# A change to a kernel

A Trainium2 kernel in raw Bass. Each change is traced through the code before it is run; then its result is given, and at the end why.

## The inputs

From the reference program:

~~~python
kernel_name = 'mk_flamingo_gated_d1_seqx_r4_a47b34'
~~~

The reference program's inputs, by name, type and shape:

~~~text
x: float32 [8, 100, 256]
ctx_1024: float32 [8, 361, 256]
g_xattn: float32 [1]
g_ffn: float32 [1]
L0_xattn_wq_w: float32 [256, 256]
L0_xattn_wk_w: float32 [256, 256]
L0_xattn_wv_w: float32 [256, 256]
L0_xattn_dense_w: float32 [256, 256]
L0_xattn_wq_b: float32 [256]
L0_xattn_wk_b: float32 [256]
L0_xattn_wv_b: float32 [256]
L0_xattn_dense_b: float32 [256]
L0_ffn_w1: float32 [1024, 256]
L0_ffn_b1: float32 [1024]
L0_ffn_w2: float32 [256, 1024]
L0_ffn_b2: float32 [256]
~~~

## The kernel

This version passes the check below.

~~~python
from contextlib import ExitStack
import numpy as np
import concourse.bass as bass
from concourse import mybir
F32 = mybir.dt.float32
BF16 = mybir.dt.bfloat16
I32 = mybir.dt.int32
ALU = mybir.AluOpType
ACT = mybir.ActivationFunctionType
AX_X = mybir.AxisListType.X
NB, LQ, D = 8, 100, 256
LK, NH, DH = 361, 16, 16
F = 1024
P = 128
CH = D // P
FCH = F // P
KEYS = [121, 120, 120]
KOFF = [0, 121, 241]
NC = len(KEYS)
G = 4
UNITS = (NH // G) * NC
KQ = LK + LQ
EPS = 1e-5
SCALE = DH ** -0.5
TWO_ONES = float(np.array([0x3F803F80], np.uint32).view(np.float32)[0])
ROUND = 1.5 * 2.0 ** 23
QMAX = 127.0
TERMS = [(0, 0), (0, 1), (0, 2), (1, 0), (1, 1), (2, 0)]
TR = len(TERMS) * DH
STACKS = sum(1 if k == q else 2 for k, q in TERMS)
MR = 2
class Batch:
    def __init__(self, pair, odd):
        self.pair, self.odd = pair, odd
        self.n = 2 * pair + odd
    def plus(self, d):
        return Batch(self.pair + (self.odd + d) // 2, (self.odd + d) % 2)
def head_of(s):
    return (s % 2) * (NH // 2) + s // 2
def build(nc, x, ctxT, wT, w1T, w2T, cols, rows, out):
    ctx = ExitStack()
    with ctx:
        def sb(name, shape, dt=F32):
            return ctx.enter_context(nc.sbuf_tensor(name, shape, dt))
        def pb(name, shape, dt=F32):
            return ctx.enter_context(nc.psum_tensor(name, shape, dt))
        def sem(name):
            return ctx.enter_context(nc.semaphore(name))
        def pair(name):
            return [sem(f"{name}{n}") for n in range(2)]
        x_sb = sb("x_sb", [LQ, NB, D])
        xb = sb("xb", [LQ, NB, D])
        x1 = sb("x1", [LQ, 2, D])
        ctx_sb = sb("ctx_sb", [P, 2, CH, LK])
        w_sb = sb("w_sb", [P, 4, CH, D])
        w1_sb = sb("w1_sb", [P, CH, F])
        w2_sb = sb("w2_sb", [P, FCH, D])
        w1q = sb("w1q", [P, CH, F], BF16)
        w2q = sb("w2q", [P, FCH, D], BF16)
        col_sb = sb("col_sb", [P, 2, CH])
        row_sb = sb("row_sb", [P, 3 * D + F + 2])
        bv = row_sb[:, 0:D]
        bd = row_sb[:, D:2 * D]
        b2 = row_sb[:, 2 * D:3 * D]
        b1 = row_sb[:, 3 * D:3 * D + F]
        gates = row_sb[:, 3 * D + F:3 * D + F + 2]
        tg = sb("tg", [P, 2])
        bdg = sb("bdg", [P, D])
        b2g = sb("b2g", [P, D])
        ident = sb("ident", [P, P])
        identb = sb("identb", [P, P], BF16)
        ones = sb("ones", [P, P])
        bst = sb("bst", [LQ, NB, 6])
        mv = sb("mv", [LQ, NB, 2])
        ve = sb("ve", [LQ, NB])
        rstd = sb("rstd", [LQ, NB])
        nt = sb("nt", [LQ, 3, NB])
        xn = sb("xn", [LQ, D])
        xnT = sb("xnT", [P, CH, LQ])
        kqf = sb("kqf", [P, CH, KQ])
        res = sb("res", [P, CH, KQ])
        parts = sb("parts", [P, 3, CH, KQ], BF16)
        stk_flat = sb("stk", [TR + MR, 2 * NH * KQ], BF16)
        stk = stk_flat[:, :].rearrange("r (o h k) -> r o h k", o=2, h=NH)
        mx = sb("mx", [LQ, NH])
        nm = sb("nm", [LQ, MR, NH], BF16)
        nmT = sb("nmT", [MR * NH, LQ], BF16)
        va = sb("va", [KEYS[0], 2, NC, NH, 32])
        pr = sb("pr", [KEYS[0], 3, G * LQ])
        raw = sb("raw", [P, NH // G, LQ])
        rden = sb("rden", [LQ, NH])
        cn = sb("cn", [LQ, D])
        cnT = sb("cnT", [P, CH, LQ])
        wsum = sb("wsum", [P, 2])
        wmean = sb("wmean", [P, 2])
        wscale = sb("wscale", [P, 2])
        wdeq = sb("wdeq", [P, 2])
        wjunk = sb("wjunk", [P, CH * F])
        wt = sb("wt", [P, 2, CH * F])
        bstf = sb("bstf", [LQ, 6])
        mvf = sb("mvf", [LQ, 2])
        big = sb("big", [LQ, 2])
        vin = sb("vin", [LQ, 2])
        rs = sb("rs", [LQ, 2])
        ntf = sb("ntf", [LQ, 2, 2])
        am = sb("am", [LQ, 2])
        inv = sb("inv", [LQ, 2])
        fq = sb("fq", [LQ, 2])
        dq = sb("dq", [LQ, 2])
        ss = sb("ss", [LQ, 1])
        xc = sb("xc", [LQ, D])
        xq = sb("xq", [LQ, D])
        q1 = sb("q1", [LQ, D], BF16)
        q1T = sb("q1T", [P, CH, LQ], BF16)
        hb = sb("hb", [LQ, F])
        hg = sb("hg", [LQ, F])
        junk = sb("junk", [LQ, F])
        hq = sb("hq", [LQ, F])
        q2 = sb("q2", [LQ, F], BF16)
        q2T = sb("q2T", [P, FCH, LQ], BF16)
        xb2 = sb("xb2", [LQ, 2, D])
        yo = sb("yo", [LQ, 2, D])
        ps_t = pb("ps_t", [P, 3, 512])
        ps_s = pb("ps_s", [P, 2, 512])
        ps_o = pb("ps_o", [P, 512])
        ps_m = [pb(f"ps_m{n}", [P, 512]) for n in range(2)]
        s_x = sem("s_x")
        s_w = sem("s_w")
        s_col = sem("s_col")
        s_row = sem("s_row")
        s_w1 = sem("s_w1")
        s_w2 = sem("s_w2")
        ctx_loaded = pair("ctx_loaded")
        consts = sem("consts")
        passed = sem("passed")
        x_stats = sem("x_stats")
        w_bounded = sem("w_bounded")
        ident_made = sem("ident_made")
        tanh_done = sem("tanh_done")
        bias_gated = sem("bias_gated")
        xb_done = sem("xb_done")
        dve = sem("dve")
        pool = sem("pool")
        act_own = sem("act_own")
        xn_ready = sem("xn_ready")
        xnT_ready = sem("xnT_ready")
        kv_done = sem("kv_done")
        kq_out = sem("kq_out")
        p0_done = sem("p0_done")
        r1_done = sem("r1_done")
        p1_done = sem("p1_done")
        p2_done = sem("p2_done")
        stacked = pair("stacked")
        max_loaded = pair("max_loaded")
        v_ready = sem("v_ready")
        s_full = sem("s_full")
        s_read = sem("s_read")
        nm_ready = sem("nm_ready")
        t_full = sem("t_full")
        exp_done = sem("exp_done")
        pv_done = sem("pv_done")
        raw_done = sem("raw_done")
        cn_ready = sem("cn_ready")
        cnT_ready = sem("cnT_ready")
        full = pair("full")
        free = pair("free")
        w_abs = sem("w_abs")
        w_sum = sem("w_sum")
        w_scaled = sem("w_scaled")
        w_ternary = sem("w_ternary")
        mean_ready = sem("mean_ready")
        factors = sem("factors")
        q1_ready = sem("q1_ready")
        g_done = sem("g_done")
        sq_done = sem("sq_done")
        hq_ready = sem("hq_ready")
        q2_ready = sem("q2_ready")
        y_ready = sem("y_ready")
        out_done = pair("out_done")
        class Step:
            def __init__(self, b, base=0, more=0):
                n = b.n if isinstance(b.n, int) else None
                self.b = b
                self.kqv = n is None or n + 2 < NB
                self.maxs = n is None or -1 <= n < NB - 1
                self.attn = n is None or 0 <= n < NB
                self.up = n is None or 0 <= n - 1 < NB
                self.down = n is None or 0 <= n - 2 < NB
                kqv, up, down, maxs, attn = self.kqv, self.up, self.down, self.maxs, self.attn
                self.names = [name for name, there in [
                    ("K0", kqv), ("K1", kqv), ("xT", kqv), ("Q", kqv), ("V01", maxs), ("mT", maxs), ("q1T", up),
                    ("rawT", attn), ("V2", maxs), ("h0", up), ("cnT", attn), ("h1", up), ("q2T", down),
                    ("dense", attn), ("y", down)] if there]
                self.base, self.more = base, more
            def bank(self, name):
                return (self.base + self.names.index(name)) % 2
            def before(self, name):
                return (self.base + self.names.index(name)) // 2 + self.more
        starts, at = {}, 0
        for b in range(-2, NB + 2):
            starts[b] = at
            at += len(Step(Batch(b // 2, b % 2)).names)
        PAIRS = range(1, NB // 2 - 1)
        PER = starts[2 * PAIRS[0] + 2] - starts[2 * PAIRS[0]]
        assert PER % 2 == 0 and all(starts[2 * p + 2] - starts[2 * p] == PER for p in PAIRS)
        def number_of(n):
            return Step(Batch(n // 2, n % 2), starts[n])
        def steps(eng, one, own=None, links=0):
            for n in range(-2, 2 * PAIRS[0]):
                one(number_of(n))
            with eng.Fori(PAIRS[0], PAIRS[-1] + 1) as i:
                if own:
                    own[1][0] = (i - PAIRS[0]) * links
                    before = own[0][0]
                for odd in range(2):
                    one(Step(Batch(i, odd), starts[2 * PAIRS[0] + odd] - PER * PAIRS[0], PER // 2 * i))
                assert not own or own[0][0] - before == links, own[0][0] - before
            if own:
                own[1][0] = links * (len(PAIRS) - 1)
            for n in range(2 * (PAIRS[-1] + 1), NB + 2):
                one(number_of(n))
        def wait(eng, s, value):
            if not (isinstance(value, int) and value <= 0):
                eng.wait_ge(s, value)
        def take(eng, st, name):
            wait(eng, free[st.bank(name)], st.before(name))
            return ps_m[st.bank(name)]
        def given(eng, st, name):
            eng.wait_ge(full[st.bank(name)], st.before(name) + 1)
            return ps_m[st.bank(name)]
        block = ctx.enter_context(nc.Block())
        @block.sync
        def _(sp):
            sp.dma_start(w_sb[:, :, :, :], wT).then_inc(s_w, 16)
            sp.dma_start(ctx_sb[:, 0], ctxT[0]).then_inc(ctx_loaded[0], 16)
            sp.dma_start(x_sb[:, :, :], x.rearrange("b q d -> q b d")).then_inc(s_x, 16)
            sp.dma_start(col_sb[:, :, :], cols).then_inc(s_col, 16)
            sp.dma_start(row_sb[:, :], rows.partition_broadcast(P)).then_inc(s_row, 16)
            sp.dma_start(ctx_sb[:, 1], ctxT[1]).then_inc(ctx_loaded[1], 16)
            sp.dma_start(w1_sb[:, :, :], w1T).then_inc(s_w1, 16)
            sp.dma_start(w2_sb[:, :, :], w2T).then_inc(s_w2, 16)
            def stack(b, part, count):
                sp.wait_ge((p0_done, p1_done, p2_done)[part], count)
                for t, (kp, qp) in enumerate(TERMS):
                    to = stk[t * DH:(t + 1) * DH, b.odd]
                    if kp == qp == part:
                        sp.dma_start(to, parts[:, part, :, :]).then_inc(stacked[b.odd], 16)
                    elif kp == part:
                        sp.dma_start(to[:, :, 0:LK], parts[:, part, :, 0:LK]).then_inc(stacked[b.odd], 16)
                    elif qp == part:
                        sp.dma_start(to[:, :, LK:KQ], parts[:, part, :, LK:KQ]).then_inc(stacked[b.odd], 16)
            def maxima(b, st):
                sp.wait_ge(free[st.bank("mT")], st.before("mT") + 1)
                sp.dma_start(stk[TR:TR + MR, b.odd, :, LK:KQ], nmT[:, :]).then_inc(max_loaded[b.odd], 16)
            def step(st):
                b = st.b
                made = b.n + 3
                if st.kqv:
                    if not (isinstance(b.n, int) and b.n < 0):
                        sp.wait_ge(t_full, UNITS * (b.n + 1))
                        sp.sem_inc(passed, 1)
                    stack(b.plus(2), 0, made)
                if st.maxs:
                    maxima(b.plus(1), st)
                if st.kqv:
                    stack(b.plus(2), 1, made)
                    stack(b.plus(2), 2, made)
                if st.down:
                    sp.wait_ge(y_ready, b.n - 1)
                    sp.dma_start(out[bass.ds(b.n - 2, 1)].rearrange("o q d -> (o q) d"), yo[:, b.odd]
                                 ).then_inc(out_done[b.odd], 16)
            steps(sp, step)
            for odd in range(2):
                sp.wait_ge(out_done[odd], 16 * (NB // 2))
        @block.gpsimd
        def _(gp):
            n, turns = [0], [0]
            def reach(s, value):
                gp.wait_ge(s, value)
                if not isinstance(value, int):
                    gp.sem_inc(passed, 1)
            def link(ins):
                n[0] += 1
                ins.then_inc(pool, 1)
                reach(pool, n[0] + turns[0])
            link(nc.gpsimd.memset(ident[:, :], 0.0))
            link(nc.gpsimd.affine_select(out=ident[:, :], in_=ident[:, :], compare_op=ALU.not_equal, fill=1.0,
                                         base=0, pattern=[[-1, P]], channel_multiplier=1))
            nc.gpsimd.tensor_copy(identb[:, :], ident[:, :]).then_inc(ident_made, 1)
            nc.gpsimd.memset(ones[:, :], 1.0).then_inc(ident_made, 1)
            gp.wait_ge(ident_made, 2)
            nc.gpsimd.memset(stk_flat[TR:TR + MR, :].bitcast(F32), TWO_ONES).then_inc(consts, 1)
            gp.wait_ge(consts, 1)
            nc.gpsimd.memset(va[:, :, :, :, DH:32], 1.0).then_inc(consts, 1)
            gp.wait_ge(consts, 2)
            def residue(b, part):
                if part == 1:
                    gp.wait_ge(p0_done, b.n + 1)
                    nc.gpsimd.tensor_tensor(res[:, :, :], kqf[:, :, :], parts[:, 0], ALU.subtract).then_inc(r1_done, 1)
                else:
                    gp.wait_ge(p1_done, b.n + 1)
                    nc.gpsimd.tensor_tensor(parts[:, 2], res[:, :, :], parts[:, 1], ALU.subtract).then_inc(p2_done, 1)
            def ternary(k, w, wq, n, last):
                if not last:
                    gp.wait_ge(w_scaled, 1)
                    nc.gpsimd.tensor_scalar(wt[:, k], w, wscale[:, k:k + 1], ROUND, ALU.mult, ALU.add).then_inc(w_ternary, 1)
                else:
                    gp.wait_ge(w_bounded, k + 1)
                    nc.gpsimd.tensor_scalar(wq, wt[:, k], 1.0, -ROUND, ALU.mult, ALU.add).then_inc(w_ternary, 1)
            def up(b):
                reach(mean_ready, b.n + 1)
                link(nc.gpsimd.tensor_tensor(xb2[:, b.odd], x1[:, b.odd], b2g[0:LQ, :], ALU.add))
                reach(factors, b.n + 1)
                link(nc.gpsimd.tensor_scalar(xq[:, :], xc[:, :], fq[:, 0:1], ROUND, ALU.mult, ALU.add))
                nc.gpsimd.tensor_scalar(q1[:, :], xq[:, :], 1.0, -ROUND, ALU.mult, ALU.add).then_inc(q1_ready, 1)
            def down(b):
                reach(hq_ready, b.n + 1)
                nc.gpsimd.tensor_scalar(q2[:, :], hq[:, :], 1.0, -ROUND, ALU.mult, ALU.add).then_inc(q2_ready, 1)
            def step(st):
                b = st.b
                if st.kqv:
                    residue(b.plus(2), 1)
                    residue(b.plus(2), 2)
                if st.up:
                    up(b.plus(-1))
                if st.down:
                    down(b.plus(-2))
                if isinstance(b.n, int) and b.n == -1:
                    gp.wait_ge(bias_gated, 1)
                    nc.gpsimd.tensor_tensor(xb[:, :, :], x_sb[:, :, :], bdg[0:LQ, None, :].to_broadcast([LQ, NB, D]),
                                            ALU.add).then_inc(xb_done, 1)
                if isinstance(b.n, int) and b.n in (-1, 0):
                    for k, w, wq in ((0, w1_sb, w1q), (1, w2_sb, w2q)):
                        ternary(k, w[:, :, :].rearrange("p c f -> p (c f)"), wq[:, :, :].rearrange("p c f -> p (c f)"),
                                CH * F, b.n == 0)
            steps(gp, step, (n, turns), links=2 * 2)
        @block.scalar
        def _(act):
            act.sem_inc(exp_done, 3)
            act.sem_inc(raw_done, 1)
            act.wait_ge(s_row, 16)
            nc.scalar.activation(tg[:, :], gates, ACT.Tanh).then_inc(tanh_done, 1)
            def k_evict(b, st, c):
                ps = given(act, st, f"K{c}")
                if c == 0:
                    wait(act, r1_done, b.n)
                nc.scalar.activation(kqf[:, c, 0:LK], ps[:, 0:LK], ACT.Identity,
                                     bias=col_sb[:, 0, c:c + 1]).then_inc(free[st.bank(f"K{c}")], 1)
            def q_evict(b, st):
                ps = given(act, st, "Q")
                nc.scalar.activation(kqf[:, 0, LK:KQ], ps[:, 0:LQ], ACT.Identity, bias=col_sb[:, 1, 0:1])
                nc.scalar.activation(kqf[:, 1, LK:KQ], ps[:, LQ:2 * LQ], ACT.Identity,
                                     bias=col_sb[:, 1, 1:2]).then_inc(free[st.bank("Q")], 1)
            def xT_evict(b, st):
                ps = given(act, st, "xT")
                nc.scalar.activation(xnT[:, :, :], ps[:, 0:CH * LQ].rearrange("p (c q) -> p c q", c=CH),
                                     ACT.Copy).then_inc(free[st.bank("xT")], 1)
            def exps(b, u):
                c = u % NC
                act.wait_ge(t_full, UNITS * b.n + u + 1)
                act.wait_ge(pv_done, UNITS * b.n + u + 1)
                nc.scalar.activation(pr[0:KEYS[c], u % 3, :], ps_t[0:KEYS[c], u % 3, 0:G * LQ], ACT.Exp,
                                     scale=SCALE).then_inc(exp_done, 1)
            def magnitudes(k, w, n):
                wait(act, w_abs, k)
                nc.scalar.activation(wjunk[:, 0:n], w, ACT.Abs, accum_out=wsum[:, k:k + 1]).then_inc(w_abs, 1)
            def q1T_evict(st):
                ps = given(act, st, "q1T").bitcast(BF16)
                nc.scalar.activation(q1T[:, :, :], ps[:, 0:CH * LQ].rearrange("p (c q) -> p c q", c=CH),
                                     ACT.Copy).then_inc(free[st.bank("q1T")], 1)
            def gelu(b, st):
                act.wait_ge(free[st.bank("h0")], st.before("h0") + 1)
                act.wait_ge(free[st.bank("h1")], st.before("h1") + 1)
                nc.scalar.activation(hg[:, :], hb[:, :], ACT.Gelu).then_inc(g_done, 1)
                act.wait_ge(g_done, b.n + 1)
                nc.scalar.activation(junk[:, :], hg[:, :], ACT.Square, accum_out=ss[:, :]).then_inc(sq_done, 1)
            def to_steps(b):
                act.wait_ge(factors, b.n + 2)
                nc.scalar.activation(hq[:, :], hg[:, :], ACT.Copy, scale=fq[:, 1:2], bias=ROUND).then_inc(hq_ready, 1)
            def q2T_evict(st):
                ps = given(act, st, "q2T").bitcast(BF16)
                nc.scalar.activation(q2T[:, :, :], ps[:, 0:FCH * LQ].rearrange("p (c q) -> p c q", c=FCH),
                                     ACT.Copy).then_inc(free[st.bank("q2T")], 1)
            def step(st):
                b = st.b
                for u in range(UNITS):
                    if st.attn:
                        exps(b, u)
                    if st.attn and st.kqv and u == 0:
                        act.dma_start(ctx_sb[:, b.odd], ctxT[bass.ds(b.n + 2, 1)].rearrange("o p c k -> p (o c) k")
                                      ).then_inc(ctx_loaded[b.odd], 16)
                    if st.kqv and u in (4, 5):
                        k_evict(b.plus(2), st, u - 4)
                    if st.kqv and u == 5:
                        xT_evict(b.plus(2), st)
                    if st.kqv and u == 6:
                        q_evict(b.plus(2), st)
                if st.attn:
                    act.wait_ge(pv_done, 3 + UNITS * (b.n + 1))
                    nc.scalar.activation(raw[:, :, :], ps_o[:, 0:NH // G * LQ].rearrange("p (g q) -> p g q", q=LQ),
                                         ACT.Copy).then_inc(raw_done, 1)
                if st.up:
                    q1T_evict(st)
                if st.down:
                    to_steps(b.plus(-2))
                if st.attn:
                    ps = given(act, st, "cnT")
                    nc.scalar.activation(cnT[:, :, :], ps[:, 0:CH * LQ].rearrange("p (c q) -> p c q", c=CH),
                                         ACT.Copy).then_inc(free[st.bank("cnT")], 1)
                if st.down:
                    q2T_evict(st)
                if st.up:
                    gelu(b.plus(-1), st)
                if isinstance(b.n, int) and b.n == -1:
                    act.wait_ge(s_w1, 16)
                    magnitudes(0, w1_sb[:, :, :].rearrange("p c f -> p (c f)"), CH * F)
                    act.wait_ge(s_w2, 16)
                    magnitudes(1, w2_sb[:, :, :].rearrange("p c f -> p (c f)"), FCH * D)
            act.wait_ge(s_col, 16)
            steps(act, step)
        @block.vector
        def _(dv):
            n = [0]
            turns = [0]
            def link(ins, between=None):
                n[0] += 1
                ins.then_inc(dve, 1)
                if between:
                    between()
                dv.wait_ge(dve, n[0] + turns[0])
            V = nc.vector
            def rsqrt(y, v, t0, t1, between=None):
                link(V.tensor_scalar(t0.bitcast(I32), v.bitcast(I32), 1, None, ALU.logical_shift_right), between)
                link(V.tensor_scalar(y.bitcast(I32), t0.bitcast(I32), -1, 0x5F3759DF, ALU.mult, ALU.add), between)
                for _ in range(3):
                    link(V.scalar_tensor_tensor(out=t0, in0=y, scalar=-0.5, in1=v, op0=ALU.mult, op1=ALU.mult), between)
                    link(V.tensor_tensor(t1, t0, y, ALU.mult), between)
                    link(V.scalar_tensor_tensor(out=y, in0=t1, scalar=1.5, in1=y, op0=ALU.add, op1=ALU.mult), between)
            dv.wait_ge(s_x, 16)
            for b in range(NB):
                V.bn_stats(bst[:, b, :], x_sb[:, b, :]).then_inc(x_stats, 1)
            for b in range(NB):
                dv.wait_ge(x_stats, b + 1)
                last = V.bn_aggr(mv[:, b, :], bst[:, b, :])
            link(last)
            link(V.tensor_scalar(ve[:, :], mv[:, :, 1], EPS, None, ALU.add))
            rsqrt(rstd[:, :], ve[:, :], nt[:, 0, :], nt[:, 1, :])
            P0_AT, P1_AT = 9, 15
            def norm(b):
                at_ = bass.ds(b.n, 1)
                V.tensor_scalar(xn[:, :], x_sb[:, at_, :].rearrange("q o d -> q (o d)"),
                                mv[:, at_, 0], rstd[:, at_], ALU.subtract, ALU.mult).then_inc(xn_ready, 1)
            def maxes(b, lo, hi):
                for s in range(lo, hi):
                    dv.wait_ge(s_full, NH * b.n + s + 1)
                    V.reduce_max(mx[:, s:s + 1], ps_s[0:LQ, s % 2, 0:LK], AX_X).then_inc(s_read, 1)
            def minus_max(b):
                dv.wait_ge(s_read, NH * (b.n + 1))
                link(V.tensor_scalar(nm[:, 0, :], mx[:, :], -1.0, None, ALU.mult))
                V.scalar_tensor_tensor(out=nm[:, 1, :], in0=mx[:, :], scalar=-1.0, in1=nm[:, 0, :],
                                       op0=ALU.mult, op1=ALU.subtract).then_inc(nm_ready, 1)
            def mT_evict(b, st):
                ps = given(dv, st, "mT")
                before = b.plus(-1)
                if not (isinstance(b.n, int) and b.n == 0):
                    dv.wait_ge(max_loaded[before.odd], 16 * (before.pair + 1))
                V.tensor_copy(nmT[:, :], ps.bitcast(BF16)[0:MR * NH, 0:LQ]).then_inc(free[st.bank("mT")], 1)
            def part0(b, st):
                dv.wait_ge(free[st.bank("Q")], st.before("Q") + 1)
                dv.wait_ge(free[1 - st.bank("Q")], st.before("K1") + 1)
                before = b.plus(-1)
                if not (isinstance(b.n, int) and b.n == 0):
                    dv.wait_ge(stacked[before.odd], 16 * STACKS * (before.pair + 1))
                V.tensor_copy(parts[:, 0], kqf[:, :, :]).then_inc(p0_done, 1)
            def part1(b):
                dv.wait_ge(r1_done, b.n + 1)
                V.tensor_copy(parts[:, 1], res[:, :, :]).then_inc(p1_done, 1)
            def values(b, st, name):
                ps = given(dv, st, name)
                chunks = (0, 1) if name == "V01" else (2,)
                if not isinstance(b.n, int) or b.n >= 2:
                    dv.wait_ge(pv_done, 3 + UNITS * (b.n - 1))
                for c in chunks:
                    last = V.tensor_tensor(
                        va[0:KEYS[c], b.odd, c, :, 0:DH],
                        ps[0:KEYS[c], (c % 2) * D:(c % 2) * D + D].rearrange("k (h d) -> k h d", d=DH),
                        bv[0:KEYS[c], :].rearrange("k (h d) -> k h d", d=DH), ALU.add)
                last.then_inc(free[st.bank(name)], 1)
            def normalize(b, st):
                ps = given(dv, st, "rawT")[0:LQ, :].rearrange("q (s e) -> q s e", e=32)
                link(V.reciprocal(rden[:, :], ps[:, :, DH]))
                V.tensor_tensor(cn[:, :].rearrange("q (s d) -> q s d", d=DH), ps[:, :, 0:DH],
                                rden[:, :, None].to_broadcast([LQ, NH, DH]), ALU.mult).then_inc(free[st.bank("rawT")], 1)
            def residual(b, st):
                ps = given(dv, st, "dense")
                V.scalar_tensor_tensor(out=x1[:, b.odd], in0=ps[0:LQ, 0:D], scalar=tg[0:LQ, 0:1],
                                       in1=xb[:, bass.ds(b.n, 1), :].rearrange("q o d -> q (o d)"),
                                       op0=ALU.mult, op1=ALU.add).then_inc(free[st.bank("dense")], 1)
                dv.wait_ge(free[st.bank("dense")], st.before("dense") + 1)
            def up_stats(b, between):
                V.bn_stats(bstf[:, :], x1[:, b.odd]).then_inc(dve, 1)
                n[0] += 1
                between()
                dv.wait_ge(dve, n[0] + turns[0])
                dv.sem_inc(passed, 1)
                V.bn_aggr(mvf[:, :], bstf[:, :]).then_inc(mean_ready, 1)
                between()
                dv.wait_ge(mean_ready, b.n + 1)
                link(V.tensor_scalar(xc[:, :], x1[:, b.odd], mvf[:, 0:1], None, ALU.subtract), between)
                V.reduce_max(big[:, 0:1], xc[:, :], AX_X, apply_absolute_value=True)
                link(V.tensor_scalar(vin[:, 0:1], mvf[:, 1:2], 1.0 + EPS, EPS * EPS, ALU.mult, ALU.add), between)
            def down_stats(b, between):
                dv.wait_ge(sq_done, b.n + 1)
                V.reduce_max(big[:, 1:2], hg[:, :], AX_X, apply_absolute_value=True)
                link(V.tensor_scalar(vin[:, 1:2], ss[:, :], 1.0 / F, EPS, ALU.mult, ALU.add), between)
            def scales(up, down, between):
                o = slice(0 if up else 1, 2 if down else 1)
                rsqrt(rs[:, o], vin[:, o], ntf[:, 0, o], ntf[:, 1, o], between)
                link(V.tensor_tensor(am[:, o], big[:, o], rs[:, o], ALU.mult), between)
                link(V.tensor_scalar(am[:, o], am[:, o], 1e-5, None, ALU.max), between)
                link(V.reciprocal(inv[:, o], am[:, o]), between)
                V.scalar_tensor_tensor(out=dq[:, o], in0=am[:, o], scalar=1.0 / QMAX, in1=wdeq[0:LQ, o],
                                       op0=ALU.mult, op1=ALU.mult)
                V.scalar_tensor_tensor(out=fq[:, o], in0=inv[:, o], scalar=QMAX, in1=rs[:, o],
                                       op0=ALU.mult, op1=ALU.mult).then_inc(factors, 1)
            def hidden(st, half):
                ps = given(dv, st, f"h{half}")
                at_ = slice(half * (F // 2), (half + 1) * (F // 2))
                V.scalar_tensor_tensor(out=hb[:, at_], in0=ps[0:LQ, :], scalar=dq[:, 0:1], in1=b1[0:LQ, at_],
                                       op0=ALU.mult, op1=ALU.add).then_inc(free[st.bank(f"h{half}")], 1)
            def result(b, st):
                ps = given(dv, st, "y")
                if not isinstance(b.n, int) or b.n >= 2:
                    dv.wait_ge(out_done[b.odd], 16 * b.pair)
                V.scalar_tensor_tensor(out=yo[:, b.odd], in0=ps[0:LQ, 0:D], scalar=dq[:, 1:2], in1=xb2[:, b.odd],
                                       op0=ALU.mult, op1=ALU.add).then_inc(free[st.bank("y")], 1)
                dv.wait_ge(free[st.bank("y")], st.before("y") + 1)
                dv.sem_inc(y_ready, 1)
            def step(st):
                b, place = st.b, [0]
                def between():
                    at_ = place[0]
                    place[0] += 1
                    if at_ == P0_AT:
                        if st.kqv:
                            part0(b.plus(2), st)
                    elif at_ == P1_AT:
                        if st.kqv:
                            part1(b.plus(2))
                    elif st.maxs and at_ < NH + 2:
                        s = at_ - (at_ > P0_AT) - (at_ > P1_AT)
                        maxes(b.plus(1), s, s + 1)
                if st.kqv:
                    norm(b.plus(2))
                if st.down:
                    down_stats(b.plus(-2), between)
                if st.up:
                    up_stats(b.plus(-1), between)
                if st.up or st.down:
                    scales(st.up, st.down, between)
                while place[0] < NH + 2:
                    between()
                if st.maxs:
                    minus_max(b.plus(1))
                    values(b.plus(1), st, "V01")
                    mT_evict(b.plus(1), st)
                if st.attn:
                    normalize(b, st)
                if st.maxs:
                    values(b.plus(1), st, "V2")
                if st.up:
                    hidden(st, 0)
                    hidden(st, 1)
                if st.attn:
                    residual(b, st)
                if st.down:
                    result(b.plus(-2), st)
                if isinstance(b.n, int) and b.n == 0:
                    for k in range(2):
                        dv.wait_ge(w_ternary, k + 1)
                        V.tensor_scalar(wt[:, k], wt[:, k], ROUND + 1.0, ROUND - 1.0, ALU.min, ALU.max).then_inc(w_bounded, 1)
                if isinstance(b.n, int) and b.n == -2:
                    dv.wait_ge(s_row, 16)
                    dv.wait_ge(tanh_done, 1)
                    V.tensor_scalar(bdg[:, :], bd, tg[:, 0:1], None, ALU.mult).then_inc(bias_gated, 1)
                    V.tensor_scalar(b2g[:, :], b2, tg[:, 1:2], None, ALU.mult).then_inc(bias_gated, 1)
                if isinstance(b.n, int) and b.n == -1:
                    dv.wait_ge(w_sum, 1)
                    link(V.tensor_scalar(wmean[:, :], ps_o[:, 0:2], 1.0 / (F * D), 1e-5, ALU.mult, ALU.max))
                    link(V.tensor_copy(wdeq[:, 0:1], wmean[:, 0:1]))
                    link(V.tensor_tensor(wdeq[:, 1:2], wmean[:, 1:2], tg[:, 1:2], ALU.mult))
                    V.reciprocal(wscale[:, :], wmean[:, :]).then_inc(w_scaled, 1)
                    dv.wait_ge(xb_done, 1)
            dv.wait_ge(s_row, 16)
            dv.wait_ge(consts, 2)
            steps(dv, step, (n, turns), links=2 * 20)
        @block.tensor
        def _(pe):
            MM = nc.tensor.matmul
            pe.sem_inc(pv_done, 3)
            def xT(b, st):
                ps = take(pe, st, "xT")
                pe.wait_ge(xn_ready, b.n + 1)
                for c in range(CH):
                    last = nc.tensor.transpose(ps[:, c * LQ:(c + 1) * LQ], xn[:, c * P:(c + 1) * P], ident[0:LQ, 0:LQ])
                last.then_inc(full[st.bank("xT")], 1)
            def keys(b, st, half):
                ps = take(pe, st, f"K{half}")
                if half == 0:
                    pe.wait_ge(ctx_loaded[b.odd], 16 * (b.pair + 1))
                for c in range(CH):
                    last = MM(ps[:, 0:LK], w_sb[:, 1, c, half * P:(half + 1) * P], ctx_sb[:, b.odd, c, :],
                              start=(c == 0), stop=(c == CH - 1))
                last.then_inc(full[st.bank(f"K{half}")], 1)
            def queries(b, st):
                ps = take(pe, st, "Q")
                pe.wait_ge(free[st.bank("xT")], st.before("xT") + 1)
                for half in range(CH):
                    for c in range(CH):
                        last = MM(ps[:, half * LQ:(half + 1) * LQ], w_sb[:, 0, c, half * P:(half + 1) * P],
                                  xnT[:, c, :], start=(c == 0), stop=(c == CH - 1))
                last.then_inc(full[st.bank("Q")], 1)
            def values(b, st, name):
                ps = take(pe, st, name)
                for k in ((0, 1) if name == "V01" else (2,)):
                    at_ = (k % 2) * D
                    for c in range(CH):
                        last = MM(ps[0:KEYS[k], at_:at_ + D], ctx_sb[:, b.odd, c, KOFF[k]:KOFF[k] + KEYS[k]],
                                  w_sb[:, 2, c, :], start=(c == 0), stop=(c == CH - 1))
                last.then_inc(full[st.bank(name)], 1)
            def scores_q(b, lo, hi):
                for s in range(lo, hi):
                    if s == 0:
                        pe.wait_ge(stacked[b.odd], 16 * STACKS * (b.pair + 1))
                    wait(pe, s_read, NH * b.n + s - 1)
                    MM(ps_s[0:LQ, s % 2, 0:LK], stk[0:TR, b.odd, s, LK:KQ], stk[0:TR, b.odd, s, 0:LK],
                       start=True, stop=True).then_inc(s_full, 1)
            def mT(b, st):
                ps = take(pe, st, "mT")
                pe.wait_ge(nm_ready, b.n + 1)
                nc.tensor.transpose(ps.bitcast(BF16)[0:MR * NH, 0:LQ], nm[:, :, :].rearrange("q m s -> q (m s)"),
                                    identb[0:LQ, 0:LQ]).then_inc(full[st.bank("mT")], 1)
            def scores_k(b, u):
                g, c = u // NC, u % NC
                if u == 0:
                    pe.wait_ge(max_loaded[b.odd], 16 * (b.pair + 1))
                pe.wait_ge(exp_done, UNITS * b.n + u + 1)
                for j in range(G):
                    s = g * G + j
                    last = MM(ps_t[0:KEYS[c], u % 3, j * LQ:(j + 1) * LQ],
                              stk[:, b.odd, s, KOFF[c]:KOFF[c] + KEYS[c]], stk[:, b.odd, s, LK:KQ],
                              start=True, stop=True)
                last.then_inc(t_full, 1)
            def mix(b, u):
                g, c = u // NC, u % NC
                if u == 0:
                    pe.wait_ge(raw_done, b.n + 1)
                    if isinstance(b.n, int) and b.n == 0:
                        pe.wait_ge(w_scaled, 1)
                pe.wait_ge(exp_done, 3 + UNITS * b.n + u + 1)
                for j in range(G):
                    last = MM(ps_o[32 * j:32 * j + 32, g * LQ:(g + 1) * LQ], va[0:KEYS[c], b.odd, c, g * G + j, :],
                              pr[0:KEYS[c], u % 3, j * LQ:(j + 1) * LQ], start=(c == 0), stop=(c == NC - 1))
                last.then_inc(pv_done, 1)
            def rawT(b, st):
                ps = take(pe, st, "rawT")
                pe.wait_ge(raw_done, b.n + 2)
                for g in range(NH // G):
                    last = nc.tensor.transpose(ps[0:LQ, g * P:(g + 1) * P], raw[:, g, :], ident[:, :])
                last.then_inc(full[st.bank("rawT")], 1)
            def cnT_(b, st):
                ps = take(pe, st, "cnT")
                pe.wait_ge(free[st.bank("rawT")], st.before("rawT") + 1)
                for c in range(CH):
                    last = nc.tensor.transpose(ps[:, c * LQ:(c + 1) * LQ], cn[:, c * P:(c + 1) * P], ident[0:LQ, 0:LQ])
                last.then_inc(full[st.bank("cnT")], 1)
            def dense(b, st):
                ps = take(pe, st, "dense")
                pe.wait_ge(free[st.bank("cnT")], st.before("cnT") + 1)
                for c in range(CH):
                    last = MM(ps[0:LQ, 0:D], cnT[:, c, :], w_sb[:, 3, c, :], start=(c == 0), stop=(c == CH - 1))
                last.then_inc(full[st.bank("dense")], 1)
            def up_T(b, st):
                ps = take(pe, st, "q1T").bitcast(BF16)
                pe.wait_ge(q1_ready, b.n + 1)
                for c in range(CH):
                    last = nc.tensor.transpose(ps[:, c * LQ:(c + 1) * LQ], q1[:, c * P:(c + 1) * P], identb[0:LQ, 0:LQ])
                last.then_inc(full[st.bank("q1T")], 1)
            def up_mm(b, st, half):
                ps = take(pe, st, f"h{half}")
                if half == 0:
                    pe.wait_ge(free[st.bank("q1T")], st.before("q1T") + 1)
                    if isinstance(b.n, int) and b.n == 0:
                        pe.wait_ge(w_ternary, 4)
                for c in range(CH):
                    last = MM(ps[0:LQ, :], q1T[:, c, :], w1q[:, c, half * (F // 2):(half + 1) * (F // 2)],
                              start=(c == 0), stop=(c == CH - 1))
                last.then_inc(full[st.bank(f"h{half}")], 1)
            def down_T(b, st):
                ps = take(pe, st, "q2T").bitcast(BF16)
                pe.wait_ge(q2_ready, b.n + 1)
                for c in range(FCH):
                    last = nc.tensor.transpose(ps[:, c * LQ:(c + 1) * LQ], q2[:, c * P:(c + 1) * P], identb[0:LQ, 0:LQ])
                last.then_inc(full[st.bank("q2T")], 1)
            def down_mm(st):
                ps = take(pe, st, "y")
                pe.wait_ge(free[st.bank("q2T")], st.before("q2T") + 1)
                for c in range(FCH):
                    last = MM(ps[0:LQ, 0:D], q2T[:, c, :], w2q[:, c, :], start=(c == 0), stop=(c == FCH - 1))
                last.then_inc(full[st.bank("y")], 1)
            HEADS_BY = [0, 0, 1, 2, 4, 5, 7, 8, 10, 11, 13, 14, 16]
            def step(st):
                b = st.b
                for u in range(UNITS):
                    if st.attn:
                        scores_k(b, u)
                    if st.kqv and u in (4, 5):
                        keys(b.plus(2), st, u - 4)
                    if st.kqv and u == 5:
                        xT(b.plus(2), st)
                    if st.kqv and u == 6:
                        queries(b.plus(2), st)
                    if st.maxs:
                        scores_q(b.plus(1), HEADS_BY[u], HEADS_BY[u + 1])
                    if st.attn and u > 0:
                        mix(b, u - 1)
                if st.attn:
                    mix(b, UNITS - 1)
                if st.maxs:
                    values(b.plus(1), st, "V01")
                    mT(b.plus(1), st)
                if st.up:
                    up_T(b.plus(-1), st)
                if st.attn:
                    rawT(b, st)
                if st.maxs:
                    values(b.plus(1), st, "V2")
                if st.up:
                    up_mm(b.plus(-1), st, 0)
                if st.attn:
                    cnT_(b, st)
                if st.up:
                    up_mm(b.plus(-1), st, 1)
                if st.down:
                    down_T(b.plus(-2), st)
                if st.attn:
                    dense(b, st)
                if st.down:
                    down_mm(st)
                if isinstance(b.n, int) and b.n == -1:
                    pe.wait_ge(w_abs, 2)
                    MM(ps_o[:, 0:2], ones[:, :], wsum[:, :], start=True, stop=True).then_inc(w_sum, 1)
            pe.wait_ge(ident_made, 2)
            pe.wait_ge(s_w, 16)
            pe.wait_ge(consts, 2)
            steps(pe, step)
IN = ["x", "ctxT", "wT", "w1T", "w2T", "cols", "rows"]
def kernel(x, ctx_1024, g_xattn, g_ffn, L0_xattn_wq_w, L0_xattn_wk_w, L0_xattn_wv_w, L0_xattn_dense_w,
           L0_xattn_wq_b, L0_xattn_wk_b, L0_xattn_wv_b, L0_xattn_dense_b,
           L0_ffn_w1, L0_ffn_b1, L0_ffn_w2, L0_ffn_b2):
    import concourse.bacc as bacc
    from concourse.bass_utils import run_bass_kernel_spmd
    a = {k: np.asarray(v) for k, v in locals().items() if isinstance(v, (np.ndarray,)) or hasattr(v, "shape")}
    kq = np.array([[(c * (NH // 2) + p % 8) * DH + p // 8 for p in range(P)] for c in range(CH)]).ravel()
    sd = np.array([head_of(s) * DH + d for s in range(NH) for d in range(DH)])
    def columns(w):
        return w.T.reshape(w.shape[1] // P, P, w.shape[0]).transpose(1, 0, 2)
    arrays = {
        "x": a["x"],
        "ctxT": a["ctx_1024"].transpose(0, 2, 1).reshape(NB, CH, P, LK).transpose(0, 2, 1, 3),
        "wT": np.stack([columns(a["L0_xattn_wq_w"][kq]), columns(a["L0_xattn_wk_w"][kq]),
                        columns(a["L0_xattn_wv_w"][sd]), columns(a["L0_xattn_dense_w"][:, sd])], axis=1),
        "w1T": columns(a["L0_ffn_w1"]),
        "w2T": columns(a["L0_ffn_w2"]),
        "cols": np.stack([a["L0_xattn_wk_b"][kq].reshape(CH, P).T, a["L0_xattn_wq_b"][kq].reshape(CH, P).T], axis=1),
        "rows": np.concatenate([a["L0_xattn_wv_b"][sd], a["L0_xattn_dense_b"], a["L0_ffn_b2"], a["L0_ffn_b1"],
                                a["g_xattn"], a["g_ffn"]]),
    }
    arrays = {k: np.ascontiguousarray(v) for k, v in arrays.items()}
    nc = bacc.Bacc("TRN2", target_bir_lowering=False, num_devices=1)
    ins = [nc.dram_tensor(k, arrays[k].shape, mybir.dt.from_np(arrays[k].dtype), kind="ExternalInput").ap() for k in IN]
    out = nc.dram_tensor("out", (NB, LQ, D), F32, kind="ExternalOutput").ap()
    build(nc, *ins, out)
    r = run_bass_kernel_spmd(nc, [arrays], core_ids=[0])
    return r.results[0]["out"]
~~~

## The check

Each version is built for the chip and then run in the instruction-level simulator with its race detector on. The run must end, and the outputs must be finite and agree with the reference within bounds. A version can fail by a data race, a semaphore race, a deadlock, NaN or inf, wrong values, a read of memory that it has not written, or a refusal by the build. The simulator fills memory that was never written with NaN and refuses most reads of bytes that still belong to an earlier tile.

## Change 1, to the kernel above

~~~diff
--- before.py
+++ after.py
@@ -177,6 +177,8 @@
         q2_ready = sem("q2_ready")
         y_ready = sem("y_ready")
         out_done = pair("out_done")
+        K0_AT, XT_AT, K1_AT, Q_AT = 1, 2, 3, 4
+        P0_AT, P1_AT, STEPS_AT, Q1T_AT = 5, 8, 9, 10
         class Step:
             def __init__(self, b, base=0, more=0):
                 n = b.n if isinstance(b.n, int) else None
@@ -188,8 +190,8 @@
                 self.down = n is None or 0 <= n - 2 < NB
                 kqv, up, down, maxs, attn = self.kqv, self.up, self.down, self.maxs, self.attn
                 self.names = [name for name, there in [
-                    ("K0", kqv), ("K1", kqv), ("xT", kqv), ("Q", kqv), ("V01", maxs), ("mT", maxs), ("q1T", up),
-                    ("rawT", attn), ("V2", maxs), ("h0", up), ("cnT", attn), ("h1", up), ("q2T", down),
+                    ("K0", kqv), ("xT", kqv), ("K1", kqv), ("Q", kqv), ("q1T", up), ("h0", up), ("h1", up),
+                    ("mT", maxs), ("rawT", attn), ("V01", maxs), ("cnT", attn), ("q2T", down), ("V2", maxs),
                     ("dense", attn), ("y", down)] if there]
                 self.base, self.more = base, more
             def bank(self, name):
@@ -355,6 +357,16 @@
                 ps = given(act, st, "xT")
                 nc.scalar.activation(xnT[:, :, :], ps[:, 0:CH * LQ].rearrange("p (c q) -> p c q", c=CH),
                                      ACT.Copy).then_inc(free[st.bank("xT")], 1)
+            def part0(b, st):
+                act.wait_ge(free[st.bank("Q")], st.before("Q") + 1)
+                act.wait_ge(free[st.bank("K1")], st.before("K1") + 1)
+                before = b.plus(-1)
+                if not (isinstance(b.n, int) and b.n == 0):
+                    act.wait_ge(stacked[before.odd], 16 * STACKS * (before.pair + 1))
+                nc.scalar.activation(parts[:, 0], kqf[:, :, :], ACT.Copy).then_inc(p0_done, 1)
+            def part1(b):
+                act.wait_ge(r1_done, b.n + 1)
+                nc.scalar.activation(parts[:, 1], res[:, :, :], ACT.Copy).then_inc(p1_done, 1)
             def exps(b, u):
                 c = u % NC
                 act.wait_ge(t_full, UNITS * b.n + u + 1)
@@ -372,6 +384,7 @@
                 act.wait_ge(free[st.bank("h0")], st.before("h0") + 1)
                 act.wait_ge(free[st.bank("h1")], st.before("h1") + 1)
                 nc.scalar.activation(hg[:, :], hb[:, :], ACT.Gelu).then_inc(g_done, 1)
+            def squares(b):
                 act.wait_ge(g_done, b.n + 1)
                 nc.scalar.activation(junk[:, :], hg[:, :], ACT.Square, accum_out=ss[:, :]).then_inc(sq_done, 1)
             def to_steps(b):
@@ -389,20 +402,26 @@
                     if st.attn and st.kqv and u == 0:
                         act.dma_start(ctx_sb[:, b.odd], ctxT[bass.ds(b.n + 2, 1)].rearrange("o p c k -> p (o c) k")
                                       ).then_inc(ctx_loaded[b.odd], 16)
-                    if st.kqv and u in (4, 5):
-                        k_evict(b.plus(2), st, u - 4)
-                    if st.kqv and u == 5:
+                    if st.kqv and u in (K0_AT, K1_AT):
+                        k_evict(b.plus(2), st, (K0_AT, K1_AT).index(u))
+                    if st.kqv and u == XT_AT:
                         xT_evict(b.plus(2), st)
-                    if st.kqv and u == 6:
+                    if st.kqv and u == Q_AT:
                         q_evict(b.plus(2), st)
+                    if st.kqv and u == P0_AT:
+                        part0(b.plus(2), st)
+                    if st.kqv and u == P1_AT:
+                        part1(b.plus(2))
+                    if st.down and u == STEPS_AT:
+                        to_steps(b.plus(-2))
+                    if st.up and u == Q1T_AT:
+                        q1T_evict(st)
                 if st.attn:
                     act.wait_ge(pv_done, 3 + UNITS * (b.n + 1))
                     nc.scalar.activation(raw[:, :, :], ps_o[:, 0:NH // G * LQ].rearrange("p (g q) -> p g q", q=LQ),
                                          ACT.Copy).then_inc(raw_done, 1)
                 if st.up:
-                    q1T_evict(st)
-                if st.down:
-                    to_steps(b.plus(-2))
+                    gelu(b.plus(-1), st)
                 if st.attn:
                     ps = given(act, st, "cnT")
                     nc.scalar.activation(cnT[:, :, :], ps[:, 0:CH * LQ].rearrange("p (c q) -> p c q", c=CH),
@@ -410,7 +429,7 @@
                 if st.down:
                     q2T_evict(st)
                 if st.up:
-                    gelu(b.plus(-1), st)
+                    squares(b.plus(-1))
                 if isinstance(b.n, int) and b.n == -1:
                     act.wait_ge(s_w1, 16)
                     magnitudes(0, w1_sb[:, :, :].rearrange("p c f -> p (c f)"), CH * F)
@@ -445,9 +464,11 @@
             link(last)
             link(V.tensor_scalar(ve[:, :], mv[:, :, 1], EPS, None, ALU.add))
             rsqrt(rstd[:, :], ve[:, :], nt[:, 0, :], nt[:, 1, :])
-            P0_AT, P1_AT = 9, 15
             def norm(b):
                 at_ = bass.ds(b.n, 1)
+                if not (isinstance(b.n, int) and b.n == 0):
+                    dv.wait_ge(p0_done, b.n)
+                    dv.sem_inc(passed, 1)
                 V.tensor_scalar(xn[:, :], x_sb[:, at_, :].rearrange("q o d -> q (o d)"),
                                 mv[:, at_, 0], rstd[:, at_], ALU.subtract, ALU.mult).then_inc(xn_ready, 1)
             def maxes(b, lo, hi):
@@ -465,16 +486,6 @@
                 if not (isinstance(b.n, int) and b.n == 0):
                     dv.wait_ge(max_loaded[before.odd], 16 * (before.pair + 1))
                 V.tensor_copy(nmT[:, :], ps.bitcast(BF16)[0:MR * NH, 0:LQ]).then_inc(free[st.bank("mT")], 1)
-            def part0(b, st):
-                dv.wait_ge(free[st.bank("Q")], st.before("Q") + 1)
-                dv.wait_ge(free[1 - st.bank("Q")], st.before("K1") + 1)
-                before = b.plus(-1)
-                if not (isinstance(b.n, int) and b.n == 0):
-                    dv.wait_ge(stacked[before.odd], 16 * STACKS * (before.pair + 1))
-                V.tensor_copy(parts[:, 0], kqf[:, :, :]).then_inc(p0_done, 1)
-            def part1(b):
-                dv.wait_ge(r1_done, b.n + 1)
-                V.tensor_copy(parts[:, 1], res[:, :, :]).then_inc(p1_done, 1)
             def values(b, st, name):
                 ps = given(dv, st, name)
                 chunks = (0, 1) if name == "V01" else (2,)
@@ -538,18 +549,12 @@
                 dv.sem_inc(y_ready, 1)
             def step(st):
                 b, place = st.b, [0]
+                quiet = 6 if st.up else 0
                 def between():
-                    at_ = place[0]
+                    at_ = place[0] - quiet
                     place[0] += 1
-                    if at_ == P0_AT:
-                        if st.kqv:
-                            part0(b.plus(2), st)
-                    elif at_ == P1_AT:
-                        if st.kqv:
-                            part1(b.plus(2))
-                    elif st.maxs and at_ < NH + 2:
-                        s = at_ - (at_ > P0_AT) - (at_ > P1_AT)
-                        maxes(b.plus(1), s, s + 1)
+                    if st.maxs and 0 <= at_ < NH:
+                        maxes(b.plus(1), at_, at_ + 1)
                 if st.kqv:
                     norm(b.plus(2))
                 if st.down:
@@ -558,19 +563,20 @@
                     up_stats(b.plus(-1), between)
                 if st.up or st.down:
                     scales(st.up, st.down, between)
-                while place[0] < NH + 2:
+                while place[0] - quiet < NH:
                     between()
                 if st.maxs:
                     minus_max(b.plus(1))
-                    values(b.plus(1), st, "V01")
+                if st.up:
+                    hidden(st, 0)
+                    hidden(st, 1)
+                if st.maxs:
                     mT_evict(b.plus(1), st)
                 if st.attn:
                     normalize(b, st)
                 if st.maxs:
+                    values(b.plus(1), st, "V01")
                     values(b.plus(1), st, "V2")
-                if st.up:
-                    hidden(st, 0)
-                    hidden(st, 1)
                 if st.attn:
                     residual(b, st)
                 if st.down:
@@ -708,41 +714,41 @@
                 for c in range(FCH):
                     last = MM(ps[0:LQ, 0:D], q2T[:, c, :], w2q[:, c, :], start=(c == 0), stop=(c == FCH - 1))
                 last.then_inc(full[st.bank("y")], 1)
-            HEADS_BY = [0, 0, 1, 2, 4, 5, 7, 8, 10, 11, 13, 14, 16]
+            HEADS_BY = [0, 0, 0, 1, 2, 4, 6, 8, 9, 11, 13, 14, 16]
             def step(st):
                 b = st.b
                 for u in range(UNITS):
                     if st.attn:
                         scores_k(b, u)
-                    if st.kqv and u in (4, 5):
-                        keys(b.plus(2), st, u - 4)
-                    if st.kqv and u == 5:
+                    if st.kqv and u in (K0_AT, K1_AT):
+                        keys(b.plus(2), st, (K0_AT, K1_AT).index(u))
+                    if st.kqv and u == XT_AT:
                         xT(b.plus(2), st)
-                    if st.kqv and u == 6:
+                    if st.kqv and u == Q_AT:
                         queries(b.plus(2), st)
                     if st.maxs:
                         scores_q(b.plus(1), HEADS_BY[u], HEADS_BY[u + 1])
                     if st.attn and u > 0:
                         mix(b, u - 1)
+                    if st.up and u == Q1T_AT:
+                        up_T(b.plus(-1), st)
                 if st.attn:
                     mix(b, UNITS - 1)
+                if st.up:
+                    up_mm(b.plus(-1), st, 0)
+                    up_mm(b.plus(-1), st, 1)
                 if st.maxs:
-                    values(b.plus(1), st, "V01")
                     mT(b.plus(1), st)
-                if st.up:
-                    up_T(b.plus(-1), st)
                 if st.attn:
                     rawT(b, st)
                 if st.maxs:
-                    values(b.plus(1), st, "V2")
-                if st.up:
-                    up_mm(b.plus(-1), st, 0)
+                    values(b.plus(1), st, "V01")
                 if st.attn:
                     cnT_(b, st)
-                if st.up:
-                    up_mm(b.plus(-1), st, 1)
                 if st.down:
                     down_T(b.plus(-2), st)
+                if st.maxs:
+                    values(b.plus(1), st, "V2")
                 if st.attn:
                     dense(b, st)
                 if st.down:
~~~

### Trace

1. Hunks, in order.
   - Names: `K0_AT, XT_AT, K1_AT, Q_AT = 1, 2, 3, 4` and `P0_AT, P1_AT, STEPS_AT, Q1T_AT = 5, 8, 9, 10`.
   - `Step.names` order, which sets `ps_m` banks and the counts of `full`/`free`.
   - ACT gains `part0`, `part1` (`kqf`, `res`, `parts`, `p0_done`, `p1_done`).
   - `gelu` is split into `gelu` and `squares` (`hg`, `ss`, `g_done`, `sq_done`).
   - ACT step: evictions at u=1..4, parts at 5 and 8, `to_steps` at 9, `q1T_evict` at 10, `gelu` before the cnT eviction.
   - DVE: `norm` waits for `p0_done`; its part0/part1 go; `between` skips 6 places; the tail is reordered.
   - PE: `HEADS_BY`, places of keys/xT/queries/up_T, tail order.

2. Does PE take banks in the order of `names`? The full step on PE is K0(u1), xT(u2), K1(u3), Q(u4), q1T(u10), h0, h1, mT, rawT, V01, cnT, q2T, V2, dense, y. That equals the list, 15 names. A pair is 30, so `PER % 2 == 0` holds. Step -2 has 4 names, step -1 has 7 (K0,xT,K1,Q,mT,V01,V2), step 0 has 10, step 1 has 13, step 7 has q1T,h0,h1,rawT,cnT,q2T,dense,y, step 8 has q1T,h0,h1,q2T,y. PE follows each. The counts agree.

3. Does the eviction order suit the takes? Each take needs the tile two places earlier. V01 (9) needs mT (7), DVE; cnT (10) needs rawT (8), DVE; q2T (11) needs V01, DVE; V2 (12) needs cnT, ACT; dense (13) needs q2T, ACT; y (14) needs V2, DVE. DVE runs hidden 0, hidden 1, mT, normalize, V01, V2, residual, result, and ACT runs gelu, cnT, q2T. Both follow PE's fill order, and gelu needs only h0 and h1, filled before cnT. No cycle.

4. Can ACT block at u=9? `to_steps` waits `factors >= b.n + 2` for batch m-2, so m, the increment of step m. DVE passes 1+4+14 = 19 `between` places before it, so at_ reaches 18-6 = 12 and head 12 must be read. `HEADS_BY[9:11]` is 11, 13, so PE makes head 12 at u=9. There `scores_k(9)` needs `exp_done >= 12m+10`, which is exps 6 with the initial 3; the preceding mix(7) needs exps 7. ACT has finished exps 9 by then. Head 12 also needs heads 0..10 read, which DVE does in order. So factors arrive. This was the tightest place: head 12 falls exactly at u=9, before ACT's needed successor.

5. Can ACT block at u=10? `q1T_evict` needs PE's up_T, after scores_k(10) (exps 7), head 13 (s_read through head 11), mix(9) (exps 9), then `q1_ready`. Pool must first finish residue 2, needing `p1_done` from ACT u=8, and then `factors`. All precede u=10.

6. Units 1 to 5. K0 needs `ctx_loaded`; the DMA is issued after exps(0), whose scores PE issued before u=1. xT needs `xn_ready`, the first DVE work. K1 takes K0's bank, released at ACT u=1. Queries at u=4 wait for the xT release at ACT u=2. ACT at u=5 waits `stacked` of batch m+1, which SP issues in its step m-1 after maxima(m) and p2_done(m+1); those depend on step m-1 only. PE's head 0 at u=2 waits on the same.

7. Is part0 ordered after all writes of `kqf`? K0 (place 0) and K1 (2) share a bank; xT and Q share the other. The waits on `free[K1]` and `free[Q]` at before+1 therefore also cover K0. The first Q activation carries no increment, but ScalarE's queue is strict FIFO and the second one's is awaited. Completion of the first behind the second's increment is also what the previous DVE wait needed; on one in-order pipeline the second writes after the first. Closed.

8. Overwrites by ACT. `kqf` of the next batch: `wait(act, r1_done, b.n)` at K0 means Pool read the last one; ACT's own part0 preceded r1. `parts[:, 0]`: r1_done covers Pool, `stacked` covers the DMAs. `parts[:, 1]`: `stacked` includes part-2 DMAs, which follow p2_done, so residue 2 has read it. `res`: Pool waits `p1_done` of the earlier batch before rewriting.

9. Removed from DVE: waits on `free` of both banks, stacked and r1_done. What rested on them? `xn` is overwritten by norm(b) and read by PE's xT(b-1). The new `dv.wait_ge(p0_done, b.n)` is met by part0(b-1), after ACT's xT eviction, which waited for `full[xT]`. Batch 1 waits for 1, produced in step -2. In step m it waits m+2, produced at ACT u=5 of step m-1. It closes and cannot stall for ever.

10. `hb` is rewritten after `down_stats` waited for `sq_done` of m-2, hence after gelu. fq[:,1] is rewritten after the same wait. hq is rewritten after last step's q2T eviction, which followed Pool's read. `squares` keeps `act.wait_ge(g_done, b.n + 1)`.

11. DVE `dq` in step 8, where no maxima or normalize lie between scales and hidden: `full[h0]` follows q1, which follows `factors`, incremented by the op after dq. Safe. In step 7 hidden now precedes normalize, and the same chain covers it.

12. va and ctx: the values waits on `pv_done` are unchanged; the ctx reload follows `t_full` of scores_k(m,0), behind V2 of step m-1 in PE order, and matmuls complete in order. nmT keeps its `max_loaded` wait; nm is rewritten after the earlier mT eviction.

13. Loop link count for DVE: 1+3+14+1+1 = 20 per step, 40 per pair, as asserted; parts were never links. maxes still run 16 times through `while place[0] - quiet < NH`; `HEADS_BY` ends at 16.

14. Operands: ACT Copy SBUF fp32 to SBUF bf16 is ordinary. The parts are defined by subtraction from the stored value, so a different rounding would be carried into the next part.

15. Weighing: no fault found. The riskiest new access is norm's overwrite of `xn`, closed by `dv.wait_ge(p0_done, b.n)`; the riskiest new wait is `to_steps` at u=9, satisfied because head 12 is issued at PE u=9. The forecast is that the version passes.

Verdict before the run: it passes the check (chance of passing: 87 in 100).

### Result

The version passed the check.

## Why change 1 passed

A near version failed with a data race:

~~~text
RaceCondition: Single-core race (core 0)
WRITE(xn) without proper synchronization with prior op WRITE(xn) which is DVE instruction #29, but this WRITE is only synchronized with DVE instructions through #28.
Prior Instruction I-956 : DVE TensorScalarPtr wait:S[consts]>=2 out=[dt.float32@xn_set:[[256, 100], [1, 256]]] in=[dt.float32@x_sb_set:[[2048, 100], [1, 256]], dt.float32@mv_set:[[16, 100], [2, 1]], dt.float32@rstd_set:[[8, 100], [1, 1]]] op0=AluOpType.subtract reverse0=False op1=AluOpType.mult reverse1=False apply_transpose=False is_tensor_scalar_addr=False is_scalar_tensor_tensor=False is_tensor_tensor_scan=False negate_second_output=False  update:S[xn_ready]++1
[cut]
~~~

From that version to this one:

~~~diff
--- before.py
+++ after.py
@@ -467,4 +467,7 @@
             def norm(b):
                 at_ = bass.ds(b.n, 1)
+                if not (isinstance(b.n, int) and b.n == 0):
+                    dv.wait_ge(p0_done, b.n)
+                    dv.sem_inc(passed, 1)
                 V.tensor_scalar(xn[:, :], x_sb[:, at_, :].rearrange("q o d -> q (o d)"),
                                 mv[:, at_, 0], rstd[:, at_], ALU.subtract, ALU.mult).then_inc(xn_ready, 1)
~~~

The place most easily broken is the single `xn` buffer. Before the change, DVE's `part0` waited for `free[st.bank("Q")]`. That release follows the xT eviction, which follows PE's transpose, which follows `xn_ready`. Moving `part0` to ACT took that wait off DVE.

The near version lacks only `dv.wait_ge(p0_done, b.n)` and the `passed` increment. Its message reports a `WRITE(xn)` ordered after DVE instructions through #28, while the earlier write is #29. I-956 waits on `S[consts]>=2`, so it is the first norm, batch 0. The later write is not printed in the excerpt; it is likely batch 1's norm in step -1. In step -2 DVE then waits only on `s_row` and `tanh_done`, and neither follows `xn_ready`.

With the line, batch 1 needs `p0_done >= 1`. ACT's `part0(0)` comes after its own xT eviction, so the wait covers both the old write and PE's read. The deciding rule, from the message, is that on DVE a rewrite needs synchronization with the prior write, even on the same engine. From step -1 on, DVE's tail waits on `full` values that PE posts after xT, so the first hand-over is likely the exposed one; that is not run. The message does not name PE's read of `xn`, which the missing wait also left unordered there.

The trace in hindsight. Step 9 decided it: it asked what rested on the removed DVE waits, found `xn`, and closed it with the `p0_done` wait. It argued from PE's read, while the message names the two writes; the same chain covers both. Recounting gives 19 `between` places (4+1+14), 20 links per step, and head 12 at u=9, as steps 4 and 13 state. Step 7 rests partly on an inference: the Trainium skill's page "PSUM — Partial Sum Buffer" gives ScalarE a strict FIFO queue, but "the second writes after the first" goes further. The pass settles in the simulator the doubts over deadlock at u=9 and u=10, the bank order and the rounding of the parts. It settles nothing about the chip.

To carry over. When a block moves to another engine, list the waits that leave with it and check every single buffer the old engine rewrites later, including the first rewrite in the prologue where few other waits stand.
